# Start of the expert phase: first transposed row loads split between two DMA queues, the sync engine's tail reordered, and the vector engine's low-half work moved one tile earlier

A Trainium2 kernel in raw Bass, reviewed for correctness before it was run.

## The reference

~~~python
import numpy as np
import jax
import jax.numpy as jnp
def _softmax(x, axis=-1):
    return jax.nn.softmax(x, axis=axis)
def _gelu(x):
    return jax.nn.gelu(x, approximate=True)
def _silu(x):
    return jax.nn.silu(x)
def _sigmoid(x):
    return jax.nn.sigmoid(x)
def _layernorm(x, axis=-1, eps=1e-05):
    m = jnp.mean(x, axis=axis, keepdims=True)
    v = jnp.var(x, axis=axis, keepdims=True)
    return (x - m) / jnp.sqrt(v + eps)
def _scatter_add(tgt, idx, src, axis=0):
    return tgt.at[idx].add(src)
def _segment_sum(src, seg, n):
    return jax.ops.segment_sum(src, seg, n)
kernel_name = 'mk_prb_d1_jaxref_r4_d2ff12'
def setup_inputs(seed: int=0):
    np.random.seed(seed)
    _w = jnp.asarray
    def _L0_attn_setup():
        import jax, jax.numpy as jnp
        import numpy as np
        B, S, E, H = (2, 512, 256, 16)
        D = E // H
        NEG_INF = -1e+30
        def alibi_slopes(n_head):
            return jnp.asarray([2.0 ** (-8.0 * (i + 1) / n_head) for i in range(n_head)], dtype=jnp.float32)
        key = jax.random.key(seed)
        ks = jax.random.split(key, 5)
        scale = 0.02
        return {'x': jax.random.normal(ks[0], (B, S, E), dtype=jnp.float32), 'W_kqv': jax.random.normal(ks[1], (E, 3 * E), dtype=jnp.float32) * scale, 'b_kqv': jnp.zeros((3 * E,), dtype=jnp.float32), 'W_proj': jax.random.normal(ks[2], (E, E), dtype=jnp.float32) * scale, 'b_proj': jnp.zeros((E,), dtype=jnp.float32), 'slopes': alibi_slopes(H)}
    _L0_attn_in = _L0_attn_setup()
    def _L0_ffn_setup():
        import jax, jax.numpy as jnp
        import numpy as np
        key = jax.random.key(seed)
        k0, k1, k2, k3 = jax.random.split(key, 4)
        B, S, D, F, E = (8, 512, 256, 512, 8)
        x = jax.random.normal(k0, (B, S, D), dtype=jnp.float32)
        Wg = jax.random.normal(k1, (D, E), dtype=jnp.float32) * 0.02
        W1 = jax.random.normal(k2, (E, D, F), dtype=jnp.float32) * 0.02
        W2 = jax.random.normal(k3, (E, F, D), dtype=jnp.float32) * 0.02
        return {'x': x, 'Wg': Wg, 'W1': W1, 'W2': W2}
    _L0_ffn_in = _L0_ffn_setup()
    _d = {'L0_attn_x': _L0_attn_in['x'], 'L0_attn_W_kqv': _L0_attn_in['W_kqv'], 'L0_attn_b_kqv': _L0_attn_in['b_kqv'], 'L0_attn_W_proj': _L0_attn_in['W_proj'], 'L0_attn_b_proj': _L0_attn_in['b_proj'], 'L0_attn_slopes': _L0_attn_in['slopes'], 'L0_ffn_Wg': _L0_ffn_in['Wg'], 'L0_ffn_W1': _L0_ffn_in['W1'], 'L0_ffn_W2': _L0_ffn_in['W2']}
    _x0 = _d['L0_attn_x']
    _d['L0_attn_x'] = jax.random.normal(jax.random.fold_in(jax.random.key(seed), 1), (8, 512, 256), dtype=_x0.dtype)
    del _x0
    return _d
def reference(L0_attn_x, L0_attn_W_kqv, L0_attn_b_kqv, L0_attn_W_proj, L0_attn_b_proj, L0_attn_slopes, L0_ffn_Wg, L0_ffn_W1, L0_ffn_W2):
    def _L0_attn_ref(x, W_kqv, b_kqv, W_proj, b_proj, slopes):
        import jax, jax.numpy as jnp
        import numpy as np
        B, S, E, H = (2, 512, 256, 16)
        D = E // H
        NEG_INF = -1e+30
        def alibi_slopes(n_head):
            return jnp.asarray([2.0 ** (-8.0 * (i + 1) / n_head) for i in range(n_head)], dtype=jnp.float32)
        b, s, e = x.shape
        kqv = x @ W_kqv + b_kqv
        k, q, v = jnp.split(kqv, 3, axis=-1)
        k = k.reshape(b, s, H, D)
        q = q.reshape(b, s, H, D)
        v = v.reshape(b, s, H, D)
        attn = jnp.einsum('bqhd,bkhd->bhqk', q, k) * (1.0 / jnp.sqrt(jnp.float32(D)))
        i = jnp.arange(s)[:, None]
        j = jnp.arange(s)[None, :]
        rel = (j - i).astype(jnp.float32)
        bias = slopes[:, None, None] * jnp.tril(rel)
        bias = jnp.where(j > i, NEG_INF, bias)
        attn = jax.nn.softmax(attn + bias[None], axis=-1)
        y = jnp.einsum('bhqk,bkhd->bqhd', attn, v).reshape(b, s, e)
        return y @ W_proj + b_proj
    def _L0_ffn_ref(x, Wg, W1, W2):
        import jax, jax.numpy as jnp
        import numpy as np
        B, S, D = x.shape
        E = Wg.shape[1]
        T = B * S
        cap = max(1, T // E)
        xt = x.reshape(T, D)
        logits = xt @ Wg
        probs = jax.nn.softmax(logits, axis=-1)
        pT = probs.T
        _, top_idx = jax.lax.top_k(pT, cap)
        sel = jnp.zeros((E, T), dtype=bool).at[jnp.arange(E)[:, None], top_idx].set(True)
        masked = jnp.where(sel, pT, -jnp.inf)
        assigned = sel.any(axis=0)
        tok2exp = jnp.where(assigned, jnp.argmax(masked, axis=0), jnp.argmax(pT, axis=0))
        weights = jnp.take_along_axis(probs, tok2exp[:, None], axis=1)[:, 0]
        out = jnp.zeros_like(xt)
        for e in range(E):
            gate = jnp.where(tok2exp == e, weights, 0.0)
            h = jax.nn.gelu(xt @ W1[e], approximate=False) @ W2[e]
            out = out + gate[:, None] * h
        return out.reshape(B, S, D)
    x = L0_attn_x
    xn = _layernorm(x, axis=-1)
    x = x + _L0_attn_ref(xn, L0_attn_W_kqv, L0_attn_b_kqv, L0_attn_W_proj, L0_attn_b_proj, L0_attn_slopes) + _L0_ffn_ref(xn, L0_ffn_Wg, L0_ffn_W1, L0_ffn_W2)
    return x
_drawn_inputs = setup_inputs
def setup_inputs(seed=0):
    import zlib
    import numpy as np
    out = dict(_drawn_inputs(seed))
    spreads = {'L0_attn_b_kqv': (0.0, 0.278), 'L0_attn_b_proj': (0.0, 0.1)}
    factors = {'L0_ffn_Wg': 4.0, 'L0_ffn_W1': 3.803, 'L0_ffn_W2': 3.721, 'L0_attn_slopes': 2.909}
    for name, (base, spread) in spreads.items():
        noise = np.random.default_rng([zlib.crc32(name.encode()), seed]).standard_normal(out[name].shape)
        drawn = base * np.exp(spread * noise) if base else spread * noise
        out[name] = jnp.asarray(drawn.astype(out[name].dtype))
    for name, factor in factors.items():
        out[name] = (out[name] * factor).astype(out[name].dtype)
    return out
~~~

## The kernel before

This version passed the check below.

Parts that the change does not touch are left out, as marked.

~~~python
from contextlib import ExitStack
import concourse.bass as bass
from concourse import mybir
F32, F16, BF16 = mybir.dt.float32, mybir.dt.float16, mybir.dt.bfloat16
I32, U32 = mybir.dt.int32, mybir.dt.uint32
ALU = mybir.AluOpType
ACT = mybir.ActivationFunctionType
AX = mybir.AxisListType.X
P = 128
B, S, E, H, D = 8, 512, 256, 16, 16
T = B * S
NT = T // P
TB = S // P
EC = E // P
X, FF = 8, 512
FC = FF // P
CAP = T // X
SLOTS = 8
AHEAD = 4
OUT_BANKS = (4, 5, 0, 1)
HID_BANKS = (2, 3, 6)
HID = len(HID_BANKS)
ROWS_FIRST = 3
TILES = NT + X
WORK = TILES - 1
HG = 4
NG = H // HG
NP = H // 2
WS = 256.0
WQ = 16.0
SCORE = 1.0 / (4.0 * WQ * WQ)
POS = 32.0
SHIFT = 32768.0
NEG = -1e30 / SCORE
FAR_Q = -60000.0
EPS = 1e-5
HALF = 64
R_DATA = 3
BLOCKS = 3
ROWS = BLOCKS * D
R_SHIFT = R_DATA + ROWS
R_FREE = R_SHIFT + 2
QROWS = ROWS + 2
FARS = HALF - R_FREE
FAR = -(-S // (2 * FARS + 1))
MID = 256
VW = D + 1
ROW = 2 * E + 4
BITS = 30
ROUTED = 4
SCATTERS = ((5, 4), (6, 4))
HALVES = 3
NO_TOKEN = 1 << 20
UNITS = [((0, 3),), ((1, 3),), ((0, 2), (0, 0)), ((1, 2), (1, 0)), ((0, 1), (1, 1))]
NU = len(UNITS)
PIECES = [(0, (0,)), (1, (0,)), (0, (1, 3)), (1, (1, 3)), (None, (2,))]
PARTS = [(c, j) for c in range(2) for j in range(len(PIECES))]
NSJ = len(PARTS)
SLOTS_ROW = NSJ * NG
LEAD = 10
STEPS = [(0, u) for u in (1, 8, 15, 22, 29, 36)] + [(n, u) for n in range(1, ROUTED) for u in (2, 8, 14)]
at_slot = lambda n, u: (n + u // SLOTS_ROW, u % SLOTS_ROW // NSJ, u % NSJ)
COUNT_AT = {at_slot(n, u): it for it, (n, u) in enumerate(STEPS)}
TOTAL_AT = {at_slot(n, u + 5): it for it, (n, u) in enumerate(STEPS)}
TAKE_AT = {at_slot(n, u + 6): it for it, (n, u) in enumerate(STEPS)}
assert 2 * len(STEPS) == BITS
UNITS_BY = lambda n, u: min((n * SLOTS_ROW + u + LEAD) // 2, NU * NG * (B - 1))
UNITS_AT = lambda n, u: range(UNITS_BY(n, u) if n + u else 0, UNITS_BY(n, u + 1))
TURN = SLOTS_ROW - LEAD + 1
PROJECT = {(2, 7): 0, (2, 9): 1, (3, 4): 2, (3, 7): 3}
RESIDUAL = {(2, 8): 0, (3, 0): 1, (3, 5): 2, (3, 8): 3}
W_AT = (0, 512, 1024, 896)
W_ALL = 1280
PIECES_AT = {3: (0,), 6: (1, 2, 3)}
NQ = 4
def layer(nc, x, w_kqv, b_kqv, w_proj, b_proj, slopes, wg, w1, w2, out):
    x_t = x.rearrange("b (t p) e -> b p t e", p=P)
    qk_d = [nc.dram_tensor(f"{n}_parts", [B, 2, r, NP * S], F16, kind="Internal").ap() for n, r in (("k", ROWS), ("q", QROWS))]
    xa_d = nc.dram_tensor("x_plus_attention", [T, E], F32, kind="Internal").ap()
    ws_d = nc.dram_tensor("expert_parts", [X, P, 2, 2, 1024], F16, kind="Internal").ap()
    xs_d = nc.dram_tensor("sorted_rows", [TILES * P, ROW], F16, kind="Internal").ap()
    xs_words = xs_d.bitcast(I32)
    out_rows = out.rearrange("b s e -> (b s) e")
    xa_t = xa_d.rearrange("(b t p) e -> b p t e", p=P, t=TB)
    with ExitStack() as ctx:
        def sb(name, shape, dt):
            return ctx.enter_context(nc.sbuf_tensor(name, shape, dt))
        def sem(name):
            return ctx.enter_context(nc.semaphore(name))
        def sems(name, n=2):
            return [sem(f"{name}{i}") for i in range(n)]
        ps = ctx.enter_context(nc.psum_tensor("ps", [P, 8, 512], F32))
# ... lines 93 to 155 left out
        K_POS, K_ONES = slice(0, 3), slice(32, 34)
        K_FAR, Q_FAR = slice(64, 64 + 2 * FARS), slice(96, 96 + 2 * FARS)
# ... lines 158 to 184 left out
        at[0] = 0
        xT = cut(8 * 4 * P * 2, F16, "p (q a c) -> p q a c", q=8, a=4)
        hg = cut(HID * FF * 4, F32, "p (q c) -> p q c", q=HID)
        hh = cut(HID * 2 * FF * 2, F16, "p (q a c) -> p q a c", q=HID, a=2)
        assert at[0] <= 4 * W_ALL
        at[0] = 4 * W_ALL
# ... lines 191 to 214 left out
        s_made, exp_made, sel_made = sem("s_made"), sem("exp_made"), sem("sel_made")
        y_zero, y_made, y_copied, y_normal = sem("y_zero"), sem("y_made"), sem("y_copied"), sem("y_normal")
        pj_made, xadd_made = sem("pj_made"), sem("xadd_made")
        cnt_made, tot_made = sem("cnt_made"), sem("tot_made")
        rt_dve, rt_pe = sem("rt_dve"), sem("rt_pe")
        pos_made, scattered, list_init, w1_in, w2_in = sem("pos_made"), sem("scattered"), sem("list_init"), sem("w1_in"), sem("w2_in")
        xs_in, xT_in, h_made, hg_made, hh_made, hl_made, o_made, ob_made = (
            sems("xs_in", SLOTS), sems("xT_in", SLOTS), sem("h_made"), sem("hg_made"), sem("hh_made"),
            sem("hl_made"), sem("o_made"), sem("ob_made"))
        xg_in, ob_out = sems("xg_in", SLOTS), sems("ob_out", SLOTS)
# ... lines 225 to 241 left out
        def _(sp):
# ... lines 243 to 321 left out
            def store_quarter(q):
                x_, a_, j = q // NQ, q % NQ // 2, q % 2
                sp.wait_ge(we_lo, q + 1)
                for part in range(2):
                    sp.dma_start(ws_d[x_, :, part, a_, j * 512:(j + 1) * 512], wq_part[j][part]).then_inc(we_out[j], 16)
            def shift_rows(n):
                sp.wait_ge(c_made, n + 1)
                for e in range(2):
                    for r in range(2):
                        row = HALF * e + R_SHIFT + r
                        sp.dma_start(qs[row:row + 1, n % 2, e].rearrange("p c (t q) -> p (c t) q", q=P),
                                     cc[NP * TB * e:NP * TB * (e + 1), r, :]).then_inc(c_in[n % 2], 16)
            def pack(G):
                half, r0 = G // 2, HALF * (G % 2)
                sp.wait_ge(y_normal, G + 1)
                if half >= HALVES:
                    sp.wait_ge(pj_made, TB * ((half - HALVES) // 2 + 1))
                for j in range(HG):
                    sp.dma_start(yp[r0 + D * j:r0 + D * (j + 1), half % HALVES, :], yn[32 * j:32 * j + D, G % 2, :]
                                 ).then_inc(yp_in[G % NG], 16)
            def store_sum(n):
                sp.wait_ge(xadd_made, TB * (n + 1))
                sp.dma_start(xa_t[n], xr[:, :, :]).then_inc(xa_out, 16)
            sp.wait_ge(v_made, NT)
            for q in range(2):
                load_quarter(q)
            for q in range(NQ):
                store_quarter(q)
                load_quarter(q + 2)
            shift_rows(0)
            for n in range(B):
                for g in range(NG):
                    q = NQ * (n + 1) + g
                    if NQ < q <= NQ * X:
                        store_quarter(q - 1)
                    if NQ * X > q + 1 and q > NQ:
                        load_quarter(q + 1)
                    if n == B - 1 and g == 0:
                        sp.wait_ge(scattered, 16 * NT)
                        for j in range(2):
                            sp.wait_ge(we_out[j], 32 * X * 2)
                        for a_ in range(2):
                            sp.dma_start(w1_sb[:, :, a_, :], ws_d[:, :, a_, 0, :].rearrange("x p w -> p x w")).then_inc(w1_in, 16)
                    if n == B - 1 and g == 2:
                        sp.wait_ge(s_made, NSJ * NG * (B - 1))
                        sp.dma_start(w2_h, ws_d[:, :, 0, 1, :].rearrange("x p w -> p x w")).then_inc(w2_in, 16)
                        sp.dma_start(w2_l, ws_d[:, :, 1, 1, :].rearrange("x p w -> p x w")).then_inc(w2_in, 16)
                    if g == 3 and n < B - 1:
                        shift_rows(n + 1)
                    if g == 3:
                        pack(NG * n)
                    if g == 3 and n > 0:
                        store_sum(n - 1)
                        sp.wait_ge(xa_out, 16 * n)
                        load_x(n)
                    if n < B - 2:
                        sp.wait_ge(s_made, NSJ * (NG * n + g + 1))
                        load_group(n + 2, g)
                    if NG * n + g >= 2 and g != 2 and (n, g) != (B - 1, NG - 1):
                        pack(NG * n + g - 2)
            def load_rows(s, q):
                sp.dma_start_transpose(out=xT[:, q], in_=xs_d[s * P:(s + 1) * P, 0:2 * E]).then_inc(xT_in[q], 16)
            def load_tokens(s, q):
                sp.dma_start(token[:, q, :], xs_words[s * P:(s + 1) * P, E:E + 2]).then_inc(xs_in[q], 16)
            sp.wait_ge(y_made, NG * B - 1)
            strips = {1: NG * B - 3, 2: NG * B - 2, 3: NG * B - 1}
            for q in range(SLOTS):
                load_rows(q, q)
                if q in strips:
                    pack(strips[q])
                if q % 2:
                    load_tokens(q - 1, q - 1)
                    load_tokens(q, q)
            store_sum(B - 1)
            for s in range(SLOTS, SLOTS + ROWS_FIRST):
                sp.wait_ge(h_made, s - SLOTS + 1)
                load_rows(s, s % SLOTS)
            for k in range(1, WORK // SLOTS):
                for q in range(SLOTS):
                    s = k * SLOTS + q
                    sp.wait_ge(h_made, s + ROWS_FIRST - SLOTS + 1)
                    load_rows(s + ROWS_FIRST, (q + ROWS_FIRST) % SLOTS)
                    sp.wait_ge(ob_out[q], k * 16)
                    load_tokens(s, q)
            for s in range(WORK // SLOTS * SLOTS, WORK):
                if s + ROWS_FIRST < WORK:
                    sp.wait_ge(h_made, s + ROWS_FIRST - SLOTS + 1)
                    load_rows(s + ROWS_FIRST, (s + ROWS_FIRST) % SLOTS)
                sp.wait_ge(ob_out[s % SLOTS], 16 * (WORK // SLOTS))
                load_tokens(s, s % SLOTS)
            for q in range(SLOTS):
                sp.wait_ge(ob_out[q], 16 * (WORK // SLOTS + (q < WORK % SLOTS)))
        @block.gpsimd
        def _(pool):
            step = [0]
            def mark(ins):
                step[0] += 1
                ins.then_inc(pool_step, 1)
                pool.wait_ge(pool_step, step[0])
            for m in (id16, idb, idf):
                pool.memset(m[:, :], 0.0).then_inc(pool_step, 1)
            step[0] += 3
            mark(pool.memset(epst[:, :], EPS))
            pool.sem_inc(const_made, 1)
            for m in (id16, idb, idf):
                pool.affine_select(out=m[:, :], in_=m[:, :], compare_op=ALU.not_equal, fill=1.0, base=0,
                                   pattern=[[-1, P]], channel_multiplier=1).then_inc(const_made, 1)
            def halves_of_rows(n):
                pool.wait_ge(xn_made, n + 1)
                v = xnp[:, n * TB:(n + 1) * TB, :]
                mark(pool.tensor_copy(v[:, :, 0:E], xn))
                pool.tensor_tensor(v[:, :, E:2 * E], xn, v[:, :, 0:E], ALU.subtract).then_inc(xw_made, 1)
            for p in range(2):
                for e in range(2):
                    pool.memset(qs[:, p, e].rearrange("r c n -> r (c n)").bitcast(F32), 0.0).then_inc(zeros, 1)
            halves_of_rows(0)
            pool.memset(ones[:, :], 1.0).then_inc(pool_step, 1)
            pool.memset(tri[:, :], 1.0).then_inc(pool_step, 1)
            pool.memset(own[:, :], 1.0).then_inc(pool_step, 1)
            step[0] += 3
            mark(pool.memset(maxmask[:, :], 0.0))
            blocks = own[:, :].rearrange("p (e a) -> p e a", e=X)
            mark(pool.affine_select(out=blocks, in_=blocks, compare_op=ALU.is_ge, fill=0.0, base=0,
                                    pattern=[[-P // X, X], [0, P // X]], channel_multiplier=1))
            mark(pool.affine_select(out=blocks, in_=blocks, compare_op=ALU.is_ge, fill=0.0, base=P // X - 1,
                                    pattern=[[P // X, X], [0, P // X]], channel_multiplier=-1))
            pool.affine_select(out=tri[:, :], in_=tri[:, :], compare_op=ALU.is_ge, fill=0.0, base=-1,
                               pattern=[[1, P]], channel_multiplier=-1).then_inc(const_made, 1)
            pool.affine_select(out=maxmask[:, :], in_=maxmask[:, :], compare_op=ALU.is_ge, fill=NEG, base=0,
                               pattern=[[-1, P]], channel_multiplier=1).then_inc(const_made, 1)
            pool.memset(seg[:, :, :], 1.0).then_inc(const_made, 1)
            for p in range(2):
                pool.memset(vt[:, 4 * p:4 * p + 4].rearrange("p b t h w -> p (b t h) w")[:, :, D:VW], 1.0).then_inc(const_made, 1)
            pool.memset(empty[:, :], 0.0).then_inc(const_made, 1)
            pool.memset(thr[:, :], 0.0).then_inc(const_made, 1)
            halves_of_rows(1)
            mark(pool.iota(posi[K_POS, :], pattern=[[int(POS), S]], base=-MID * int(POS), channel_multiplier=0))
            mark(pool.tensor_copy(c_rows[K_POS, :], posi[K_POS, :]))
            mark(pool.memset(c_rows[K_ONES, :], SHIFT))
# ... lines 461 to 517 left out
            for n in range(B):
# ... lines 519 to 521 left out
                for g in range(NG):
                    G = NG * n + g
# ... lines 524 to 557 left out
            def scatter_c(s, k, q):
                wait_apart(pool, ob_made, s + 1)
                pool.indirect_dma_start(out=out_rows, out_offset=bass.IndirectOffsetOnAxis(ap=token[:, q, 0:1].bitcast(U32), axis=0),
                                        in_=ob[:, q, :], in_offset=None,
                                        bounds_check=T - 1, oob_is_err=False).then_inc(ob_out[q], 16)
            pool.wait_ge(y_made, NG * B)
            mark(pool.memset(xg[:, :, :], 0.0))
            pool.wait_ge(xa_out, 16 * B)
            for q in range(AHEAD):
                tile_c(q, 0, q)
            for k in range(0, WORK // SLOTS):
                for q in range(SLOTS):
                    s2 = q + AHEAD
                    tile_c(k * SLOTS + s2, k + s2 // SLOTS, s2 % SLOTS)
                    scatter_c(k * SLOTS + q, k, q)
            k = WORK // SLOTS
            for q in range(WORK % SLOTS):
                s2 = q + AHEAD
                if s2 < WORK % SLOTS:
                    tile_c(k * SLOTS + s2, k, s2)
                scatter_c(k * SLOTS + q, k, q)
        @block.scalar
        def _(act):
# ... lines 581 to 592 left out
            act.activation(std[:, 0:1], epst[:, 0:1], ACT.Sqrt, bias=epst[:, 0:1]).then_inc(act_step, 1)
            act.wait_ge(act_step, 1)
            root(0)
            act.wait_ge(w_in, 96)
            for k in range(EC):
                act.activation(w_h[:, k, 0:2 * E].rearrange("p (c d h) -> p c d h", d=D, h=8),
                               wk_f[:, k, 0:2 * E].rearrange("p (c h d) -> p c d h", d=D, h=8),
                               ACT.Copy, scale=WQ).then_inc(w_split, 1)
            act.activation(w_h[:, :, 2 * E:], wk_f[:, :, 2 * E:], ACT.Copy, scale=WS).then_inc(w_split, 1)
            act.activation(bqk[:, :], bqk[:, :], ACT.Copy, scale=WQ).then_inc(act_step, 1)
            act.wait_ge(act_step, 2)
            take_rows(0)
            root(1)
            for n in range(B):
                def hi(c):
                    act.wait_ge(qk_made, 4 * n + c + 1)
                    after(act, parts_out[n % 2][c], 32 * (n // 2))
                    act.activation(pt[n % 2][c][:, 0, :], bank[2 + c], ACT.Identity, bias=bqk[:, c:c + 1]).then_inc(hi_made, 1)
                if n < B - 3:
                    act.wait_ge(x_free, n + 1)
                    act.dma_start(xin[n % 3], x_t[n + 3]).then_inc(x_in[n % 3], 16)
                for c in range(4):
                    hi(c)
                if n < B - 1:
                    take_rows(n + 1)
                if n < B - 2:
                    root(n + 2)
                for t in range(TB):
                    act.wait_ge(v_made, 4 * n + t + 1)
                    vb = bank[6 + t % 2]
                    act.activation(vt[:, n, t, :, 0:D], vb[:, 0:E].rearrange("p (h d) -> p h d", h=H), ACT.Copy, scale=1.0 / WS)
                    act.activation(lg[:, 4 * n + t, :], vb[:, E:E + X], ACT.Copy, scale=1.0 / WS).then_inc(v_used, 1)
            act.wait_ge(lg_made, 1)
            act.activation(pe8[:, :, :], lg[:, :, :], ACT.Exp).then_inc(exp8, 1)
            def expert_high(q):
                j = q % 2
                act.wait_ge(we_in[j], 16 * (q // 2 + 1))
                after(act, we_out[j], 32 * (q // 2))
                act.activation(wq_part[j][0], wq[j], ACT.Copy, scale=WS)
                act.activation(wq[j], wq[j], ACT.Copy, scale=WS).then_inc(we_hi, 1)
            def copy_y(G):
                act.wait_ge(y_made, G + 1)
                after(act, y_normal, G - 1)
                act.activation(ysb[:, G % 2, :], bank[6], ACT.Copy).then_inc(y_copied, 1)
            for q in range(NQ):
                expert_high(q)
            for n in range(B):
                for g in range(NG):
                    G = NG * n + g
                    after(act, y_made, G - 1)
                    for k, (c, j) in enumerate(PARTS):
                        v = NSJ * G + k
                        h0, (e, ts) = HG * (g % 2) + 2 * c, PIECES[j]
                        src, c0 = bank[4 + v % 2], W_AT[ts[0]]
                        if e is None:
                            src, dst = src.rearrange("p (e n) -> p e n", e=2), pr_all[:, h0:h0 + 2, c0:c0 + S // 2]
                        else:
                            dst = pr_all[:, h0 + e, c0:c0 + S]
                        act.wait_ge(s_made, v + 1)
                        act.activation(dst, src, ACT.Exp, scale=SCORE).then_inc(exp_made, 1)
                        if k == 8 and G >= 1:
                            copy_y(G - 1)
                        if k == 5 and n < X - 1:
                            expert_high(NQ * (n + 1) + g)
            copy_y(NG * B - 1)
            def gelu(s):
                q = s % HID
                act.wait_ge(h_made, s + 1)
                after(act, hl_made, s - HID + 1)
                act.activation(hg[:, q, :], bank[HID_BANKS[q]], ACT.Gelu, scale=1.0 / WS).then_inc(hg_made, 1)
                act.wait_ge(hg_made, s + 1)
                after(act, o_made, s - HID + 1)
                act.activation(hh[:, q, 0, :], hg[:, q, :], ACT.Copy).then_inc(hh_made, 1)
            for s in range(WORK):
                gelu(s)
        @block.vector
        def _(dve):
            step = [0]
            def mark(ins):
                step[0] += 1
                ins.then_inc(dve_step, 1)
                dve.wait_ge(dve_step, step[0])
            def measure(n):
                dve.wait_ge(x_in[n % 3], 16 * (n // 3 + 1))
                for t in range(TB):
                    last = dve.bn_stats(bst[:, t, :], xin[n % 3][:, t, :])
                mark(last)
                after(dve, std_made, n)
                for t in range(TB):
                    last = dve.bn_aggr(mv[:, t, :], bst[:, t, :])
                last.then_inc(stats, 1)
            def normal_rows(n):
                dve.wait_ge(std_made, n + 1)
                mark(dve.reciprocal(rstd[:, :], std[:, :]))
                after(dve, xw_made, n)
                for t in range(TB):
                    last = dve.tensor_scalar(xn[:, t, :], xin[n % 3][:, t, :], mv[:, t, 0:1], rstd[:, t:t + 1],
                                             ALU.subtract, ALU.mult)
                last.then_inc(xn_made, 1)
                dve.wait_ge(xn_made, n + 1)
                dve.sem_inc(x_free, 1)
            measure(0)
            normal_rows(0)
            dve.wait_ge(w_split, 3)
            for k in range(EC):
                for c in range(4):
                    lo, hi = w_l[:, k, c * P:(c + 1) * P], w_h[:, k, c * P:(c + 1) * P]
                    dve.scalar_tensor_tensor(out=lo.rearrange("p (d h) -> p d h", h=8),
                                             in0=wk_f[:, k, c * P:(c + 1) * P].rearrange("p (h d) -> p d h", d=D), scalar=WQ,
                                             in1=hi.rearrange("p (d h) -> p d h", h=8), op0=ALU.mult, op1=ALU.subtract)
            mark(dve.scalar_tensor_tensor(out=w_l[:, :, 2 * E:], in0=wk_f[:, :, 2 * E:], scalar=WS, in1=w_h[:, :, 2 * E:],
                                          op0=ALU.mult, op1=ALU.subtract))
            dve.sem_inc(w_split, 1)
            measure(1)
            def slope_parts():
                al = slice(0, 3)
                dve.wait_ge(sl_in, 16)
                dve.wait_ge(const_made, 4)
                mark(dve.tensor_scalar(sl[al, 1, :], sl[al, 0, :], 1.0 / (SCORE * POS), None, ALU.mult))
                for r in range(3):
                    mark(dve.tensor_copy(slb[al, r, :], sl[al, 1 + r, :]))
                    if r < 2:
                        mark(dve.tensor_tensor(sl[al, 2 + r, :], sl[al, 1 + r, :], slb[al, r, :], ALU.subtract))
                mark(dve.tensor_scalar(sl[al, 4, :], slb[al, 0, :], idf[al, 0:1], None, ALU.mult))
                for r in (1, 2):
                    mark(dve.scalar_tensor_tensor(out=sl[al, 4 + r, :], in0=slb[al, r, :], scalar=idf[al, r:r + 1],
                                                  in1=sl[al, 3 + r, :], op0=ALU.mult, op1=ALU.add))
                dve.sem_inc(sl_made, 1)
            for n in range(B):
# ... lines 722 to 808 left out
            TT = lambda *a, **k: mark(dve.tensor_tensor(*a, **k))
# ... lines 810 to 857 left out
                mark(dve.tensor_tensor_scan(r8[:, 4, :], r8[:, 0, :], r8[:, 3, :], 0.0, ALU.mult, ALU.add))
                TT(r8[:, 5, :], r8[:, 4, :], r8[:, 3, :], ALU.subtract)
                mark(dve.tensor_scalar(r8[:, 5, :], r8[:, 5, :], float(P), None, ALU.mult))
            def place_tokens():
                TT(rr[0][:, :, :], rr[0][:, :, :], e8(r8[:, 5, :]), ALU.add)
                TT(rr[0][:, :, :], rr[0][:, :, :], hit[:, :, :], ALU.mult)
                mark(dve.tensor_reduce(r32[:, 4, :], by_t(rr[0]), AX, ALU.add))
                mark(dve.tensor_copy(pos[:, :], r32[:, 4, :]))
                mark(dve.tensor_copy(xnp[:, :, 2 * E:2 * E + 2].bitcast(I32).rearrange("p t a -> p (t a)"), tok[:, :]))
                mark(dve.tensor_copy(xnp[:, :, 2 * E + 2:].bitcast(F32).rearrange("p t a -> p (t a)"), r32[:, 3, :]))
                dve.sem_inc(pos_made, 1)
            def list_experts():
                dve.wait_ge(list_init, 16)
                TT(ecmp[:, :, :], r8[:, 4, :][:, None, :].broadcast_to([P, TILES, X]), sno[:, :, :], ALU.is_le)
                mark(dve.tensor_reduce(eidf[:, :], ecmp[:, :, :], AX, ALU.add))
                mark(dve.tensor_scalar(eidf[:, :], eidf[:, :], float(X - 1), None, ALU.min))
                groups = lambda ap: ap.rearrange("p (a s) -> p a s", s=SLOTS)
                TT(groups(eidf[:, :]), groups(eidf[:, :]), place[:, None, :].broadcast_to([P, TILES // SLOTS, SLOTS]),
                   ALU.mult)
                mark(dve.tensor_reduce(r8[:, 0, 0:TILES // SLOTS], groups(eidf[:, :]), AX, ALU.add))
                mark(dve.tensor_copy(codes[:, :], r8[:, 0, 0:TILES // SLOTS]))
                dve.sem_inc(pos_made, 1)
            routing = {(0, 2): mark_ties, (0, 6): places_left, (1, 0): pick, (1, 2): rank, (1, 6): choose, (2, 1): weigh,
                       (2, 8): lay_tiles, (3, 3): place_tokens, (3, 7): list_experts}
            for n in range(B):
                for g in range(NG):
                    for k in range(NSJ):
                        u = NSJ * g + k
                        for m in UNITS_AT(n, u):
                            row_max(1 + m // (NU * NG), m // NU % NG, m % NU)
                        if n < B - 1 and u == TURN + 1:
                            make_shift(n + 1)
                        if k == 2 and NG * n + g >= 2:
                            invert(NG * n + g - 2)
                        if n > 0 and (g, k) in RESIDUAL:
                            residual(n - 1, RESIDUAL[g, k], bank[7][:, 0:E])
                        if (n, g, k) == (0, 0, 1):
                            turn_back()
                        if (n, g, k) in TAKE_AT:
                            bisect_take(TAKE_AT[n, g, k])
                        if (n, g, k) in COUNT_AT:
                            bisect_count(COUNT_AT[n, g, k])
                        if n == ROUTED and (g, k) in routing:
                            routing[g, k]()
            def low(s):
                q = s % HID
                dve.wait_ge(hh_made, s + 1)
                dve.tensor_tensor(hh[:, q, 1, :], hg[:, q, :], hh[:, q, 0, :], ALU.subtract).then_inc(hl_made, 1)
            def combine(s, k, q):
                dve.wait_ge(o_made, s + 1)
                dve.wait_ge(xg_in[q], k * 16 + 16)
                after(dve, ob_out[q], k * 16)
                dve.scalar_tensor_tensor(out=ob[:, q, :], in0=bank[OUT_BANKS[q % len(OUT_BANKS)]][:, 0:E],
                                         scalar=token[:, q, 1:2].bitcast(F32), in1=xg[:, q, :],
                                         op0=ALU.mult, op1=ALU.add).then_inc(ob_made, 1)
            invert(NG * B - 2)
            invert(NG * B - 1)
            low(0)
            dve.wait_ge(xr_made, B)
            for j in range(2):
                dve.wait_ge(pj_made, TB * (B - 1) + 2 * j + 2)
                v = xr[:, 2 * j:2 * j + 2, :]
                dve.tensor_tensor(v, bank[7 - 2 * j].rearrange("p (t e) -> p t e", t=2), v, ALU.add).then_inc(xadd_made, 2)
            low(1)
            for s in range(WORK):
                if s + HID - 1 < WORK:
                    low(s + HID - 1)
                combine(s, s // SLOTS, s % SLOTS)
        @block.tensor
        def _(pe):
            pe.wait_ge(const_made, 4)
            def six(out, lhs, rhs):
                terms = [(0, 0), (0, 1), (1, 0)]
                for k in range(EC):
                    for j, (a_, b_) in enumerate(terms):
                        last = pe.matmul(out, lhs(a_, k), rhs(b_, k), start=(k == 0 and j == 0),
                                         stop=(k == EC - 1 and j == 2))
                return last
            def turn_rows(n):
                pe.wait_ge(xw_made, n + 1)
                after(pe, t_used, 2 * n)
                for t in range(TB):
                    for a_ in range(2):
                        for k in range(EC):
                            last = pe.transpose(bank[a_].bitcast(F16)[:, k * S + t * P:k * S + (t + 1) * P],
                                                xnp[:, n * TB + t, (a_ * EC + k) * P:(a_ * EC + k + 1) * P], id16[:, :])
                last.then_inc(t_made, 1)
            turn_rows(0)
            pe.wait_ge(w_split, 4)
            W = (w_h, w_l)
            for n in range(B):
                pe.wait_ge(t_used, 2 * n + 2)
                xt_n = xt[n % 2]
                for c in range(4):
                    after(pe, lo_made, 4 * (n - 1) + c + 1)
                    six(bank[2 + c], lambda a_, k: W[a_][:, k, c * P:(c + 1) * P],
                        lambda b_, k: xt_n[:, b_, k, :]).then_inc(qk_made, 1)
                if n < B - 1:
                    turn_rows(n + 1)
                for t in range(TB):
                    after(pe, v_used, 4 * n + t - 1)
                    six(bank[6 + t % 2][:, 0:E + X], lambda a_, k: xt_n[:, a_, k, t * P:(t + 1) * P],
                        lambda b_, k: W[b_][:, k, 2 * E:3 * E + X]).then_inc(v_made, 1)
            pe.wait_ge(lo_made, 4 * B)
            pe.wait_ge(v_used, NT)
            pe.wait_ge(cst_in, 48)
            for i in range(2):
                last = pe.matmul(bank[7][:, 0:E], bv[:, i:i + 1].broadcast_to([P, P]), wp[:, i, :], start=(i == 0), stop=(i == 1))
            last.then_inc(bias_made, 1)
            pe.wait_ge(y_zero, 1)
            def max_unit(n1, g, k):
                u = NU * (NG * n1 + g) + k
                p1 = n1 % 2
                if k == 0:
                    pe.wait_ge(grp_in[p1][g], 64 * (n1 // 2 + 1))
                after(pe, max_made, u - 1)
                for e in range(2):
                    dst, c0 = bank[2 * (u % 2) + e], 0
                    ends = [P * (t + 1) for _, t in UNITS[k]]
                    total, step = sum(ends), ends[-1]
                    diag = dst[:, total - step * len(ends):total].rearrange("p (a n) -> p a n", n=step)[:, :, step - P:]
                    pe.matmul(diag, idb[:, :], maxmask[:, None, :].broadcast_to([P, len(ends), P]),
                              start=True, stop=False, skip_group_check=True)
                    for (i, t), w in zip(UNITS[k], ends):
                        last = pe.matmul(dst[:, c0:c0 + w], qs[:, p1, e, 2 * g + i, P * t:P * (t + 1)],
                                         ks[:, p1, 2 * g + i, 0:w], start=False, stop=True, skip_group_check=True)
                        c0 += w
                last.then_inc(sm_made, 1)
            def scores(n, g, k):
                v = NSJ * (NG * n + g) + k
                i, j = PARTS[k]
# ... lines 989 to 1002 left out
            def with_v(G, blocks):
# ... lines 1004 to 1012 left out
                if t == TB - 1:
                    last.then_inc(y_made, 1)
            def turn_max(n1):
                pe.wait_ge(max_made, NU * NG * (n1 + 1))
# ... lines 1017 to 1058 left out
            for n in range(B):
                for g in range(NG):
                    G = NG * n + g
# ... lines 1062 to 1099 left out
            def up(s, e):
                q, q8 = s % HID, s % SLOTS
                pe.wait_ge(xT_in[q8], s // SLOTS * 16 + 16)
                after(pe, hg_made, s - HID + 1)
                terms = [(0, 0), (0, 1), (1, 0)]
                for f in range(FC):
                    for k in range(EC):
                        for j, (a_, b_) in enumerate(terms):
                            c0 = k * FF + f * P
                            last = pe.matmul(bank[HID_BANKS[q]][:, f * P:(f + 1) * P],
                                             w1_sb[:, bass.ds(e, 1), a_, c0:c0 + P].rearrange("p x w -> p (x w)"),
                                             xT[:, q8, b_ * EC + k, :], start=(k == 0 and j == 0),
                                             stop=(k == EC - 1 and j == 2))
                last.then_inc(h_made, 1)
            def down(s, e):
                q, out = s % HID, bank[OUT_BANKS[s % len(OUT_BANKS)]]
                pe.wait_ge(hl_made, s + 1)
                after(pe, ob_made, s - len(OUT_BANKS) + 1)
# ... lines 1118 to 1130 left out
            def work_out(s):
                if s < WORK:
                    if s % SLOTS == 0 and s:
                        code[0] = experts_of(s // SLOTS)
# ... lines 1135 to 1149 left out
            pe.wait_ge(w2_in, 32)
            for s in range(WORK):
                down(s, e[s])
                if s + HID < WORK:
                    up(s + HID, e[s + HID])
                    work_out(s + HID + 1)
_INS = ['L0_attn_x', 'L0_attn_W_kqv', 'L0_attn_b_kqv', 'L0_attn_W_proj', 'L0_attn_b_proj', 'L0_attn_slopes',
        'L0_ffn_Wg', 'L0_ffn_W1', 'L0_ffn_W2']
def kernel(**inputs):
# ... lines 1159 to 1164 left out
    for name in _INS:
        a = _np.ascontiguousarray(inputs[name])
        arrays[f"in_{name}_dram"] = a
        args.append(nc.dram_tensor(f"in_{name}_dram", a.shape, _mybir.dt.from_np(a.dtype), kind="ExternalInput").ap())
    args.append(nc.dram_tensor("out_0_dram", (B, S, E), _mybir.dt.float32, kind="ExternalOutput").ap())
# ... lines 1170 to 1173 left out
~~~

## The change

The change shortens the hand-over from attention to the expert tiles. The scalar engine's queue issues the transposed loads of the first `ROWS_ACT` sorted row tiles as soon as the shared probability buffer is free, while the sync queue handles the last `pack` strips, the token loads and the remaining rows. The vector engine also makes the low half of tile `s + HID` before it combines tile `s`, so the tensor engine waits less for `hl_made`.

~~~diff
--- before.py
+++ after.py
@@ -20,8 +20,9 @@
 OUT_BANKS = (4, 5, 0, 1)
 HID_BANKS = (2, 3, 6)
 HID = len(HID_BANKS)
 ROWS_FIRST = 3
+ROWS_ACT = 4
 TILES = NT + X
 WORK = TILES - 1
 HG = 4
 NG = H // HG
@@ -382,18 +383,21 @@
             def load_rows(s, q):
                 sp.dma_start_transpose(out=xT[:, q], in_=xs_d[s * P:(s + 1) * P, 0:2 * E]).then_inc(xT_in[q], 16)
             def load_tokens(s, q):
                 sp.dma_start(token[:, q, :], xs_words[s * P:(s + 1) * P, E:E + 2]).then_inc(xs_in[q], 16)
-            sp.wait_ge(y_made, NG * B - 1)
-            strips = {1: NG * B - 3, 2: NG * B - 2, 3: NG * B - 1}
-            for q in range(SLOTS):
-                load_rows(q, q)
-                if q in strips:
-                    pack(strips[q])
-                if q % 2:
-                    load_tokens(q - 1, q - 1)
-                    load_tokens(q, q)
+            pack(NG * B - 3)
+            load_tokens(0, 0)
+            load_tokens(1, 1)
+            pack(NG * B - 2)
+            load_tokens(2, 2)
+            load_tokens(3, 3)
+            pack(NG * B - 1)
+            load_rows(ROWS_ACT, ROWS_ACT)
             store_sum(B - 1)
+            for q in range(ROWS_ACT, SLOTS):
+                if q > ROWS_ACT:
+                    load_rows(q, q)
+                load_tokens(q, q)
             for s in range(SLOTS, SLOTS + ROWS_FIRST):
                 sp.wait_ge(h_made, s - SLOTS + 1)
                 load_rows(s, s % SLOTS)
             for k in range(1, WORK // SLOTS):
@@ -653,8 +657,11 @@
                         if k == 8 and G >= 1:
                             copy_y(G - 1)
                         if k == 5 and n < X - 1:
                             expert_high(NQ * (n + 1) + g)
+            act.wait_ge(y_made, NG * B - 1)
+            for q in range(ROWS_ACT):
+                act.dma_start_transpose(out=xT[:, q], in_=xs_d[q * P:(q + 1) * P, 0:2 * E]).then_inc(xT_in[q], 16)
             copy_y(NG * B - 1)
             def gelu(s):
                 q = s % HID
                 act.wait_ge(h_made, s + 1)
@@ -918,11 +925,12 @@
                 dve.wait_ge(pj_made, TB * (B - 1) + 2 * j + 2)
                 v = xr[:, 2 * j:2 * j + 2, :]
                 dve.tensor_tensor(v, bank[7 - 2 * j].rearrange("p (t e) -> p t e", t=2), v, ALU.add).then_inc(xadd_made, 2)
             low(1)
+            low(2)
             for s in range(WORK):
-                if s + HID - 1 < WORK:
-                    low(s + HID - 1)
+                if s + HID < WORK:
+                    low(s + HID)
                 combine(s, s // SLOTS, s % SLOTS)
         @block.tensor
         def _(pe):
             pe.wait_ge(const_made, 4)
~~~

## The check

The check is the build for the chip, then a run in the instruction-level simulator with its race detector on. The run must end, and the outputs must be finite and agree with the reference within bounds. The ways it can end:

A. it passes
B. a data race: two accesses to the same memory (SBUF, PSUM or DRAM) that nothing orders, a PSUM bank conflict among them
C. a semaphore race: a wait that different increments can meet, or an increment or clear that is not ordered with a wait and can change what the wait sees
D. deadlock or hang: instructions wait on each other for ever, whether the build finds the cycle, the simulator stops, or the run times out
E. NaN or inf turns up in an output or on the way
F. wrong values: finite, but they differ from the reference by more than the check allows
G. a read of memory that was never written or still holds another tile's data, or an access out of bounds
H. the build refuses the kernel: no space, an operand or instruction that the hardware rules do not allow, or a check of the builder such as low-precision accumulation
I. the chip stops the program with an error

## The review, before the run

**xT over the probability buffer.** `xT` starts at `at[0] = 0`. `xT`, `hg` and `hh` take 8192 + 6144 + 6144 = 20480 bytes, which matches four heads of `W_ALL` fp32 values. `xT` therefore lies within heads 0 to 3, the even groups, whose last user is G = 30. The scalar engine waits `y_made >= NG * B - 1` = 31, so `with_v` of group 30 has finished. G = 31 uses heads 4 to 7. The scalar engine's own Exp writes are ordered through `exp_made`, the tensor engine and `y_made`. Slots 4 to 7 come from SP after `pack(31)`, which waits `y_normal >= 32`. Safe.

**xs_d read from a new queue.** The scalar engine never waits on `scattered`. SP does, at (n, g) = (7, 0), before it issues `pack(26)` and `pack(27)`. The projection of n = 6 at (2, 7) should consume those strips through `yp_in`. `y_made` 31 follows in tensor-engine order, so the order is transitive. The consuming wait is in lines left out.

**xT_in counts.** Slots 0 to 3 get 16 from the scalar queue. The next 16 come from SP's `load_rows(s, s % SLOTS)`, behind `h_made >= s - SLOTS + 1`. `up` had already waited for the first 16 by then. No wait can be met by the wrong increment.

**Token loads.** Tokens 0 and 1 lose the direct `y_made >= 31` wait and now follow `y_normal >= 30`. Tokens 2 and 3 move from `y_normal >= 32` to 31. This matters only if `token` aliases something that group 30 or 31 still uses. The first four heads of `pr_all` are filled exactly by `xT`, `hg` and `hh`, so `token` is not there. For tokens 0 and 1 the old bound would already have raced with anything used by G = 31. An alias live only until G = 30 is unlikely.

**SP progress.** `store_sum(B - 1)` now stands before rows 5 to 7 and tokens 4 to 7. It needs `xadd_made` = 32, hence `low(0)`, `up(0)`, row 0 and the last projections. Rows 0 to 4 and all strips are issued by then. The tensor engine's loop issues `up(s + HID)` after `down(s)`, so only tiles 0 to 2 go up before `down(0)`, and rows 5 to 7 are not needed. The pool waits for `xa_out` and then needs tokens 0 to 3, which are already issued.

**Scalar progress.** `y_made` 31 needs only work already issued by the scalar engine. `copy_y(31)` follows the DMA issues and does not wait for their completion. No cycle.

**Vector order.** `low(s + 3)` before `combine(s)` needs `gelu(s + 3)`, which needs `up(s + 3)`, `hl_made >= s + 1` and `o_made >= s + 1`. `down(s)` needs `ob_made >= s - 3`, which is `combine(s - 4)`, already done. Nothing in the chain needs `combine(s)`. The calls cover 0 to 38 exactly once.

**Buffer reuse.** The write of `hh[:, q, 1]` by `low(s + 3)` follows `down(s)` through `o_made` and `hh_made`. `hg` is guarded by `hl_made`. Output banks keep `after(pe, ob_made, s - len(OUT_BANKS) + 1)`. Bank 5 is read by the residual add before `low(1)`, and `down(1)` waits `hl_made >= 2`. Safe.

**Shapes and numerics.** The transpose operands match `load_rows`; the scalar queue may issue a DMA transpose. The arithmetic is unchanged.

**Least trust.** The scalar queue's four transposes and SP's `load_rows(ROWS_ACT, ROWS_ACT)` can be in flight together. SP waits for `y_normal` 32, not for completion of `xT_in[0..3]`. The Trainium skill's "DMA: Bandwidth & Descriptors" says that two transposing streams in flight can silently corrupt both destinations. This is a real hardware hazard and should be serialised. The slots are disjoint and each has its own semaphore, so a detector that compares memory accesses should see no conflict. A special rule for transposes would change the result.

Chances: A 0.71, B 0.12, C 0.03, D 0.04, E 0.01, F 0.04, G 0.01, H 0.03, I 0.01.

Forecast: A

## The result

The version failed with a data race.

~~~text
RaceCondition: Serialization hazard (transpose DMA then transpose DMA): the earlier instruction completes at semaphore $187 >= 16 and engine SP has only waited for $187 >= 0 when the current instruction issues; two descriptor streams (different issuing engines or SWDGE queues) may have crossbar transposes in flight at the same time. On trn2 both complete with status ok while whole source rows can land in the wrong columns of both destinations. Make that engine wait for the value the earlier instruction completes at, its full completion count: a smaller count, or waiting only until the earlier instruction has issued, is not enough.
Earlier instruction:
I-3152 : ACT DmaTransposeAnt wait:S[y_made]>=31 out=[dt.float16@pr_all_set:[[20480, 128], [128, 4], [1, 128]]] in=[dt.float16@sorted_rows_set:[[516, 128], [1, 512]]] tile_src_rows=16 tile_src_cols=128  update:S[xT_in0]+=16
Current instruction:
I-782 :  SP DmaTransposeAnt out=[dt.float16@pr_all_set+2048:[[20480, 128], [128, 4], [1, 128]]] in=[dt.float16@sorted_rows_set+264192:[[516, 128], [1, 512]]] tile_src_rows=16 tile_src_cols=128  update:S[xT_in4]+=16
~~~

## The repair

A later version passed the same check. Against the failing version:

~~~diff
--- before.py
+++ after.py
@@ -385,18 +385,20 @@
             def load_tokens(s, q):
                 sp.dma_start(token[:, q, :], xs_words[s * P:(s + 1) * P, E:E + 2]).then_inc(xs_in[q], 16)
             pack(NG * B - 3)
             load_tokens(0, 0)
             load_tokens(1, 1)
             pack(NG * B - 2)
             load_tokens(2, 2)
             load_tokens(3, 3)
             pack(NG * B - 1)
+            for q in range(ROWS_ACT):
+                sp.wait_ge(xT_in[q], 16)
             load_rows(ROWS_ACT, ROWS_ACT)
             store_sum(B - 1)
             for q in range(ROWS_ACT, SLOTS):
                 if q > ROWS_ACT:
                     load_rows(q, q)
                 load_tokens(q, q)
             for s in range(SLOTS, SLOTS + ROWS_FIRST):
                 sp.wait_ge(h_made, s - SLOTS + 1)
                 load_rows(s, s % SLOTS)
~~~

## Why

**The fault.** The change puts DMA transposes on two issuing engines. The scalar engine issues four of them after `act.wait_ge(y_made, NG * B - 1)`, in the loop `act.dma_start_transpose(out=xT[:, q], ...).then_inc(xT_in[q], 16)` for `q` from 0 to 3. The sync engine issues `load_rows(ROWS_ACT, ROWS_ACT)` right after `pack(NG * B - 1)`, and no printed line before it waits on `xT_in[0]` to `xT_in[3]`.

**The pair in the message.** The earlier instruction is on ACT, carries `wait:S[y_made]>=31` and updates `xT_in0`, so it is the trip `q = 0` of the new loop. The current one is on SP and updates `xT_in4`. Its output starts at `pr_all_set+2048`, and 4 slots of 4 × 128 elements make 2048. Its input starts at `sorted_rows_set+264192`, and 4 × 128 rows of 516 elements make 264192. It is `load_rows(4, 4)`.

**Why the order fails.** `pack(31)` makes SP wait for `y_normal >= 32`. In the scalar engine's code, the four transposes stand before `copy_y(NG * B - 1)`, which feeds the last strip through `y_copied`. The step from `y_copied` to `y_normal` is in lines left out. At best this shows that the transposes have been issued.

An issued DMA is not a finished one. Its completion is the full 16 on `xT_in[q]`, and the tool reports that SP "has only waited for $187 >= 0". The two destinations are disjoint. The report is a serialization hazard between two descriptor streams, not an overlap of bytes.

In the version before, the eight first `load_rows` calls and all later ones in the sync engine's tail came from SP. They formed one stream, so the rule had nothing to object to there.

**The repair.** The added lines are `for q in range(ROWS_ACT):` and `sp.wait_ge(xT_in[q], 16)`, placed before `load_rows(ROWS_ACT, ROWS_ACT)`. SP now waits for the full count of each of the four scalar transposes before its own first transpose.

The value 16 can come only from the scalar engine's transfers here. The second increment of those semaphores comes from SP's `load_rows(s, s % SLOTS)` for `s` from 8 on, later in SP's own code. Rows 5 to 7 and everything after also stand behind the waits.

This cures the hazard rather than silencing the check, because it is the order the message asks for. Waiting on `xT_in[0]` alone would leave the other three scalar transposes unordered with `load_rows(4, 4)`; that variant is not run.

**What has nothing to do with it.** The repaired version keeps the reordered token loads, the earlier `store_sum(B - 1)` and the `low(s + HID)` change, and it passes. None of these caused the failure.

**Not settled.** The message names one pair only. The runs do not show whether the checker would also have reported the other scalar transposes, or rows 5 to 7. They also do not show whether the simulator's values would have been wrong, since the race detector ended the run first.

## On a chip

Yes, it could do harm. The Trainium skill's "DMA: Bandwidth & Descriptors" reports, as measured on trn2, that transposes from two streams in flight together can put whole source rows in the wrong columns of both destinations, with status ok and full semaphore counts. This kernel itself was not run on a chip, so how often it would strike here is not shown.

## The review in hindsight

The review found the exact pair. It named the scalar queue's four transposes and `load_rows(ROWS_ACT, ROWS_ACT)`, and noted that SP waits for `y_normal` 32 and not for `xT_in[0..3]`. It said the pair "should be serialised", yet it forecast A with 0.71 and gave B only 0.12.

The step that went wrong is "a detector that compares memory accesses should see no conflict". It took the race detector to look only at overlapping addresses, which the check's wording of B suggests but does not state. The next sentence, "A special rule for transposes would change the result", left the deciding question open, and the forecast then took the lenient answer.

The code was enough to decide that the hazard was real. It has `act.dma_start_transpose` on one queue and `sp.dma_start_transpose` on the other, with no `sp.wait_ge(xT_in[q], 16)` for the first four slots between them. The printed code does not show what the race detector checks, but a confirmed, unordered violation of a chip rule deserved far more than 0.12 on B. Disjoint slots and separate semaphores were no defence, because the rule concerns streams in flight and not bytes.

The review's other findings, on the vector order, the token loads and progress, fit the repaired version, which keeps those lines and passes.

## What to carry to other kernels

When a change moves some DMA transposes to another issuing engine, list every transpose on each queue. For each change of stream, look for a wait on the full completion count of the earlier stream's transposes. Disjoint destinations, separate semaphores, or a wait that only proves the earlier ones were issued do not order them. Treat an open rule of the chip as a likely failure of the check, since a race detector may enforce more than overlap of addresses.
